# A change to a kernel

A Trainium2 kernel in raw Bass. Each change is traced through the code before it is run; then its result is given, and at the end why.

## The inputs

The reference program's inputs, by name, type and shape:

~~~text
x: float32 [1250, 512]
src: int32 [20000]
dst: int32 [20000]
L0_gnn_Wq: float32 [2, 512, 512]
L0_gnn_bq: float32 [2, 512]
L0_gnn_Wk: float32 [2, 512, 512]
L0_gnn_Wv: float32 [2, 512, 512]
L0_gnn_Wo: float32 [2, 512, 512]
L0_gnn_bo: float32 [2, 512]
L0_gnn_W1: float32 [2, 256, 512]
L0_gnn_b1: float32 [2, 256]
L0_gnn_W2: float32 [2, 512, 256]
L0_gnn_b2: float32 [2, 512]
L0_gnn_g1: float32 [2, 512]
L0_gnn_beta1: float32 [2, 512]
L0_gnn_g2: float32 [2, 512]
L0_gnn_beta2: float32 [2, 512]
L0_gnn_ln_g: float32 [512]
L0_gnn_ln_b: float32 [512]
L0_ffn_and_w1: float32 [160, 160]
L0_ffn_and_b1: float32 [160]
L0_ffn_and_w2: float32 [160, 160]
L0_ffn_and_b2: float32 [160]
L0_ffn_or_w1: float32 [160, 160]
L0_ffn_or_b1: float32 [160]
L0_ffn_or_w2: float32 [160, 160]
L0_ffn_or_b2: float32 [160]
L0_ffn_xor_w1: float32 [160, 160]
L0_ffn_xor_b1: float32 [160]
L0_ffn_xor_w2: float32 [160, 160]
L0_ffn_xor_b2: float32 [160]
~~~

## The kernel

This version passes the check below. Parts that the changes do not touch are left out, as marked.

~~~python
import concourse.bass as bass
from concourse import mybir
from concourse.alu_op_type import AluOpType as ALU
from contextlib import ExitStack
F32 = mybir.dt.float32
F32R = mybir.dt.float32r
BF16 = mybir.dt.bfloat16
F16 = mybir.dt.float16
I32 = mybir.dt.int32
ACT = mybir.ActivationFunctionType
AX = mybir.AxisListType
ds = bass.ds
N, D, H, F, LAYERS, E = 1250, 512, 8, 256, 2, 20000
DH = D // H
EPS = 1e-5
P = 128
NT = 125
TILES = N // NT
DC = D // P
FC = F // P
CHUNKS = [(0, 418), (418, 416), (834, 416)]
EB = 250
BLOCKS = E // EB
GROUP = 2
GN = GROUP * NT
GROUPS = TILES // GROUP
PAIRS = H // 2
NO_EDGE = 1e30
FLOOR = -1e20
GE, ROWS_GE = 160, (0, 1, 44, 45, 46)
RESULT = 64
OPS = ("and", "or", "xor")
def gnn_ffn(nc, x, src, dst, gnn, ffn, out):
    ctx = ExitStack()
    with ctx:
        def sem(name):
            return ctx.enter_context(nc.semaphore(name))
# ... lines 38 to 44 left out
        def place(name, shape, dt, region, offset=0):
            return nc.alloc_sbuf_tensor_at(name, shape, dt, offset=at[region] + offset)
# ... lines 47 to 53 left out
        pb = ctx.enter_context(nc.psum_tensor("banks", [P, 8, 512], F32))
        ident = small("ident", [P, P], F32)
# ... lines 56 to 69 left out
        bias_d = nc.dram_tensor("edge_bias", [N, N], F32, kind="Internal").ap()
        v_d = nc.dram_tensor("values", [N, D], F32, kind="Internal").ap()
        res_d = nc.dram_tensor("residual", [P, DC, N], F32, kind="Internal").ap()
        def f32(ap):
            return ap.bitcast(F32)
# ... lines 75 to 124 left out
        turn = {k: sem("turn_" + k) for k in ("pe", "dve", "act", "pool", "sp")}
        def hold(engine, key, semaphore, value):
            engine.wait_ge(semaphore, value)
            engine.sem_inc(turn[key], 1)
        with nc.Block(no_gpsimd_drain=True) as block:
            @block.sync
            def _(sp):
                sp.dma_start(e_int[:, 0, :], dst.rearrange("(p e) -> p e", e=EB)).then_inc(e_in, 16)
                sp.dma_start(e_int[:, 1, :], src.rearrange("(p e) -> p e", e=EB)).then_inc(e_in, 16)
                xv = x.rearrange("(t p) d -> p t d", p=NT)
                half = TILES // 2
                for k in range(2):
                    sp.dma_start(xs[:, k * half:(k + 1) * half, :], xv[:, k * half:(k + 1) * half, :]).then_inc(x_in[k], 16)
                sp.wait_ge(h_split, TILES)
                sp.dma_start(res_d, t2[:, :, :]).then_inc(res_stored, 16)
                bv = bias_d.rearrange("(t p) s -> p t s", p=NT)
                with sp.Fori(0, TILES) as j:
                    sp.wait_ge(bias_ready, j + 2)
                    sp.dma_start(bv[:, ds(j, 1), :], bias[:, ds(j, 1), :]).then_inc(bias_stored, 16)
                sp.wait_ge(bias_stored, 16 * TILES)
                sp.wait_ge(res_stored, 16)
            @block.gpsimd
            def _(pool):
                nc.gpsimd.memset(ident[:, :], 0.0).then_inc(turn["pool"], 1)
                pool.wait_ge(turn["pool"], 1)
                nc.gpsimd.affine_select(out=ident[:, :], in_=ident[:, :], compare_op=ALU.not_equal, fill=1.0,
                                        base=0, pattern=[[-1, P]], channel_multiplier=1).then_inc(consts, 1)
                nc.gpsimd.iota(tile_lo[:, :], [[NT, TILES]], base=0, channel_multiplier=0,
                               allow_small_or_imprecise_dtypes=True).then_inc(consts, 1)
                nc.gpsimd.iota(tile_hi[:, :], [[NT, TILES]], base=NT, channel_multiplier=0,
                               allow_small_or_imprecise_dtypes=True).then_inc(consts, 1)
                nc.gpsimd.iota(from_front[:, :], [[0, 1]], base=1, channel_multiplier=1,
                               allow_small_or_imprecise_dtypes=True).then_inc(consts, 1)
                nc.gpsimd.iota(from_back[:, :], [[0, 1]], base=BLOCKS, channel_multiplier=-1,
                               allow_small_or_imprecise_dtypes=True).then_inc(consts, 1)
                nc.gpsimd.iota(iota[:, :], [[1, N]], base=0, channel_multiplier=0,
                               allow_small_or_imprecise_dtypes=True).then_inc(consts, 1)
                nc.gpsimd.memset(zeros[:, :], 0.0).then_inc(consts, 1)
                nc.gpsimd.memset(log_bias[:, :], 1e-18).then_inc(consts, 1)
                nc.gpsimd.memset(cut_bias[:, :], NO_EDGE).then_inc(consts, 1)
                nc.gpsimd.memset(beta_in[:, :], 0.0).then_inc(consts, 1)
                nc.gpsimd.memset(peak[:, :, :], FLOOR).then_inc(consts, 1)
                with pool.Fori(0, TILES // 2) as jj:
                    for par in range(2):
                        hold(pool, "pool", log_ready, 2 * jj + par + 1)
                        nc.gpsimd.tensor_tensor(bias[:, ds(2 * jj + par, 1), :], bias[:, ds(2 * jj + par, 1), :],
                                                cut[:, par:par + 1, :], ALU.subtract).then_inc(bias_ready, 1)
            @block.scalar
            def _(act):
                act.wait_ge(ln_asked, 1)
                nc.scalar.activation(ln_w[:, 1, :], ln_w[:, 0, :], ACT.Sqrt).then_inc(ln_root, 1)
                for i in range(TILES):
                    act.wait_ge(h_turned, i + 1)
                    nc.scalar.activation(h_hi[:, :, i * NT:(i + 1) * NT],
                                         pb[:, 6 + i % 2, 0:DC * NT].rearrange("p (c n) -> p c n", c=DC),
                                         ACT.Copy).then_inc(h_hi_ready, 1)
                act.wait_ge(consts, 11)
                act.sem_inc(counts_used, 2)
                act.sem_inc(bias_ready, 1)
                with act.Fori(0, TILES // 2) as jj:
                    for par in range(2):
                        hold(act, "act", counts_ready, 2 * jj + par + 1)
                        hold(act, "act", bias_ready, 2 * jj + 1)
                        nc.scalar.activation(cut[:, par, :], counts[par][:, 0:N], ACT.Relu, bias=cut_bias[:, :],
                                             scale=-NO_EDGE)
                        nc.scalar.activation(bias[:, ds(2 * jj + par, 1), :],
                                             counts[par][:, 0:N].rearrange("p (a n) -> p a n", a=1), ACT.Ln,
                                             bias=log_bias[:, :]).then_inc(log_ready, 1)
                        act.wait_ge(log_ready, 2 * jj + par + 1)
                        act.sem_inc(counts_used, 1)
            @block.vector
            def _(dve):
# ... lines 197 to 232 left out
                for i in range(TILES):
# ... lines 234 to 236 left out
                    nc.vector.tensor_copy(t2[:, :, cols], turned)
                    nc.vector.tensor_tensor(h_lo[:, :, cols], turned, f32(h_hi[:, :, cols]), ALU.subtract).then_inc(h_split, 1)
                dve.wait_ge(table_ready, 1)
                with dve.Fori(0, TILES) as j:
# ... lines 241 to 243 left out
                    with dve.Fori(0, n) as q:
                        for k in range(2):
# ... lines 246 to 248 left out
                            nc.vector.tensor_scalar(onehot_src[:, k, :], iota[:, :],
                                                    e_col[:, 2 + k, ds(first + q, 1)], None, ALU.is_equal).then_inc(onehot_ready, 1)
            @block.tensor
            def _(pe):
                pe.wait_ge(consts, 11)
                pe.wait_ge(e_float, 1)
                for a in range(2):
                    for k in range(2):
                        last = nc.tensor.transpose(pb[0:NT, 6, (2 * a + k) * BLOCKS:(2 * a + k + 1) * BLOCKS],
                                                   e_f[:, a, k * NT:(k + 1) * NT], ident[0:BLOCKS, 0:BLOCKS])
                last.then_inc(e_turned, 1)
                pe.wait_ge(hits_ready, 1)
                nc.tensor.transpose(pb[0:2 * TILES, 7, 0:BLOCKS], hits[:, 0:2, :].rearrange("p a j -> p (a j)"),
                                    ident[0:BLOCKS, 0:BLOCKS]).then_inc(hits_turned, 1)
                pe.wait_ge(reach_ready, 1)
                nc.tensor.matmul(pb[0:1, 7, 256:256 + 2 * TILES], reach[:, :], ident[0:2 * TILES, 0:2 * TILES],
                                 start=True, stop=True).then_inc(span_turned, 1)
                pe.wait_ge(table_ready, 1)
                pe.wait_ge(e_turned, 2)
                for i in range(TILES):
                    pe.wait_ge(h_ready, i + 1)
                    if i >= 2:
                        pe.wait_ge(h_split, i - 1)
                    for c in range(DC):
                        last = nc.tensor.transpose(pb[:, 6 + i % 2, c * NT:(c + 1) * NT], xs[:, i, c * P:(c + 1) * P],
                                                   ident[0:NT, 0:NT])
                    last.then_inc(h_turned, 1)
                pe.sem_inc(onehot_used, 2)
                with pe.Fori(0, TILES // 2) as jj:
                    for par in range(2):
                        n = pe.value_load(table[0:1, 1, ds(2 * jj + par, 1)], min_val=1, max_val=BLOCKS)
                        before = pe.value_load(table[0:1, 2, ds(2 * jj + par, 1)], min_val=0, max_val=TILES * BLOCKS)
                        hold(pe, "pe", counts_used, 2 * jj + par + 1)
                        for s in range(0, N, 512):
                            w = min(512, N - s)
                            nc.tensor.matmul(counts[par][:, s:s + w], zeros[:, 0:NT], zeros[:, 0:w], start=True, stop=True)
                        with pe.Fori(0, n) as q:
                            for k in range(2):
                                hold(pe, "pe", onehot_ready, 2 * (before + q) + k + 1)
                                for s in range(0, N, 512):
                                    w = min(512, N - s)
                                    last = nc.tensor.matmul(counts[par][:, s:s + w], onehot_dst[:, k, 0:NT],
                                                            onehot_src[:, k, s:s + w], start=False, stop=True,
                                                            skip_group_check=True)
                                last.then_inc(onehot_used, 1)
                        hold(pe, "pe", onehot_used, 2 * (before + n) + 2)
                        pe.sem_inc(counts_ready, 1)
# ... lines 296 to 300 left out
        k_lo = place("k_lo", [P, N], F32R, "RL", 37792)
        k_stack = place("k_stack", [P, H * N], F32R, "R2")
        q_t = place("q_t", [P, DC, N], F32, "R3")
        v_stage = place("v_stage", [NT, TILES, D], F32, "RA")
        scores_bias = place("scores_bias", [NT, TILES, N], F32, "RL")
        probs = place("probs", [NT, 4, N], F32, "RP")
        probs_t = place("probs_t", [NT, 2, 2, TILES, GN], F32, "R1")
        v_pair = place("v_pair", [NT, 2, TILES, 2 * DH], F32, "RV")
        q_split = place("q_split", [P, 2, GN], F32R, "R8")
        q_stack = place("q_stack", [P, 2, 2, 2, GN], F32R, "R8", 2016)
        attn = place("attn", [P, DC, N], F32, "RA")
        a_hi = place("a_hi", [P, DC, N], F32R, "R1")
        a_lo = place("a_lo", [P, DC, N], F32R, "R1", 20000)
        wo_hi, wo_lo = (place(f"wo_{s}", [P, DC, D], F32R, "RL", 8192 * i) for i, s in enumerate(("hi", "lo")))
        w1_hi, w1_lo = (place(f"w1_{s}", [P, DC, F], F32R, "RL", 16384 + 4096 * i) for i, s in enumerate(("hi", "lo")))
        w2_hi, w2_lo = (place(f"w2_{s}", [P, FC, D], F32R, "RL", 24576 + 4096 * i) for i, s in enumerate(("hi", "lo")))
        wo_nat = place("wo_nat", [P, DC, D], F32, "RL", 32768)
        w1_nat = place("w1_nat", [P, FC, D], F32, "RL", 40960)
# ... lines 319 to 326 left out
        proj = {k: sem("p_" + k) for k in ("wk", "wq", "wv", "vec", "filled", "hi", "done", "k_stored", "v_stored")}
        bias_in = [sem(f"bias_in{g}") for g in range(GROUPS)]
        v_in = [sem("v_in0"), sem("v_in1")]
        q_in = [sem("q_in0"), sem("q_in1")]
        att = {k: sem("a_" + k) for k in ("q_hi", "q_split", "s_ready", "s_free", "peak", "neg_peak", "exp", "mass", "inv", "probs",
                                          "t_ready", "t_free0", "t_free1", "o_ready", "o_free")}
        oph = {k: sem("o_" + k) for k in ("wo", "w1", "w2", "res", "filled", "hi", "done", "a_hi", "a_lo", "asked", "root",
                                          "t_done", "h1_hi", "h1_lo", "r_hi", "r_lo", "h_hi", "h_lo", "stored", "step")}
# ... lines 335 to 337 left out
        def weight(w, c):
            return w.rearrange("l (c p) i -> p (l c) i", p=P)
        with nc.Fori(0, LAYERS) as layer:
# ... lines 341 to 343 left out
            ring_of = {"wk": 0, "wq": 1, "wv": 0}
            splits = [t for t, j in enumerate(jobs) if j[0] in ("wk", "wq", "wv", "k")]
            last_of = {kind: max(t for t, j in enumerate(jobs) if j[0] == kind) for kind in ("wk", "wq", "wv", "k", "q", "v")}
            with nc.Block(no_gpsimd_drain=True) as block:
                @block.sync
                def _(sp):
                    clear(sp, oph.values())
                    for name, w, t in (("wk", gnn["Wk"], w_nat[0]), ("wq", gnn["Wq"], w_nat[1]), ("wv", gnn["Wv"], w_nat[2])):
                        sp.dma_start(t[:, :, :], weight(w, DC)[:, ds(layer * DC, DC), :]).then_inc(proj[name], 16)
                    for name, col, n in (("bq", BQ, DC), ("bo", BO, DC), ("b2", B2, DC), ("g1", G1, DC), ("beta1", BE1, DC),
                                         ("g2", G2, DC), ("beta2", BE2, DC), ("b1", B1, FC)):
                        with nc.allow_non_contiguous_dma("one column per 128 features"):
                            sp.dma_start(vec[:, col:col + n],
                                         gnn[name].rearrange("l (c p) -> p (l c)", p=P)[:, ds(layer * n, n)]).then_inc(proj["vec"], 16)
                    for c in range(DC):
                        sp.wait_ge(proj["done"], 2 * DC + 3 * (c + 1))
                        for half in range(2):
                            own, other = slice(half * DH, half * DH + DH), slice((1 - half) * DH, (1 - half) * DH + DH)
                            cols = slice((2 * c + half) * N, (2 * c + half + 1) * N)
                            sp.dma_start(f32(k_stack[own, cols]), f32(k_hi[own, :])).then_inc(proj["k_stored"], 16)
                            sp.dma_start(f32(k_stack[other, cols]), f32(k_lo[own, :])).then_inc(proj["k_stored"], 16)
                    sp.wait_ge(proj["done"], len(jobs))
                    sp.dma_start(v_d.rearrange("(t p) d -> p t d", p=NT), v_stage[:, :, :]).then_inc(proj["v_stored"], 16)
                    sp.wait_ge(proj["k_stored"], 64 * DC)
                    sp.wait_ge(proj["v_stored"], 16)
                    sp.wait_ge(proj["vec"], 128)
                @block.tensor
                def _(pe):
                    for t, job in enumerate(jobs):
                        bank = pb[:, t % 8, :]
                        if t >= 8:
                            pe.wait_ge(proj["done"], t - 7)
                        if job[0] in ("wk", "wq", "wv"):
                            i = job[1]
                            nat = w_nat[("wk", "wq", "wv").index(job[0])]
                            if i == 0:
                                pe.wait_ge(proj[job[0]], 16)
                            for c in range(DC):
                                mm = nc.tensor.transpose(bank[:, c * P:(c + 1) * P], nat[:, c, i * P:(i + 1) * P], ident[:, :])
                        else:
                            kind = job[0]
                            pe.wait_ge(proj["done"], last_of["w" + kind] + 1)
                            r = ring_of["w" + kind]
                            terms = ((wt_hi[r], h_hi), (wt_lo[r], h_hi), (wt_hi[r], h_lo))
                            steps = [(i, w, h) for i in range(DC) for w, h in terms]
                            for s, (i, w, h) in enumerate(steps):
                                edge = dict(start=s == 0, stop=s == len(steps) - 1)
                                if kind == "v":
                                    n = job[1]
                                    mm = nc.tensor.matmul(bank[0:NT, 0:D], h[:, i, n * NT:(n + 1) * NT], w[:, i, :], **edge)
                                else:
                                    c, (s0, sn) = job[1], CHUNKS[job[2]]
                                    mm = nc.tensor.matmul(bank[:, 0:sn], w[:, i, c * P:(c + 1) * P], h[:, i, s0:s0 + sn], **edge)
                        mm.then_inc(proj["filled"], 1)
                @block.scalar
                def _(act):
                    for t in splits:
                        job, bank = jobs[t], pb[:, t % 8, :]
                        act.wait_ge(proj["filled"], t + 1)
                        if job[0] == "k":
                            s0, sn = CHUNKS[job[2]]
                            if job[1] and not job[2]:
                                act.wait_ge(proj["k_stored"], 64 * job[1])
                            nc.scalar.activation(k_hi[:, s0:s0 + sn], bank[:, 0:sn], ACT.Copy).then_inc(proj["hi"], 1)
                        else:
                            nc.scalar.activation(wt_hi[ring_of[job[0]]][:, job[1], :], bank, ACT.Copy).then_inc(proj["hi"], 1)
                @block.vector
                def _(dve):
                    dve.wait_ge(proj["vec"], 128)
                    for t, job in enumerate(jobs):
                        bank = pb[:, t % 8, :]
                        if t in splits:
                            dve.wait_ge(proj["hi"], splits.index(t) + 1)
                        else:
                            dve.wait_ge(proj["filled"], t + 1)
                        if job[0] == "k":
                            s0, sn = CHUNKS[job[2]]
                            op = nc.vector.tensor_tensor(k_lo[:, s0:s0 + sn], bank[:, 0:sn], f32(k_hi[:, s0:s0 + sn]), ALU.subtract)
                        elif job[0] == "q":
                            c, (s0, sn) = job[1], CHUNKS[job[2]]
                            op = nc.vector.tensor_scalar(q_t[:, c, s0:s0 + sn], bank[:, 0:sn], vec[:, BQ + c:BQ + c + 1],
                                                         float(DH) ** -0.5, ALU.add, ALU.mult)
                        elif job[0] == "v":
                            op = nc.vector.tensor_copy(v_stage[:, job[1], :], bank[0:NT, :])
                        else:
                            r = ring_of[job[0]]
                            op = nc.vector.tensor_tensor(wt_lo[r][:, job[1], :], bank, f32(wt_hi[r][:, job[1], :]), ALU.subtract)
                        op.then_inc(proj["done"], 1)
            TURNS = PAIRS // 2
            BODY = 2 * GROUPS
            UNITS = 4 * BODY
            PARTS = ((0, 4), (4, 4), (8, 2))
            T_LAG, PV_LAG = 2, 6
            SLOTS = 4 * (BODY - 1) + PV_LAG + 4
            part_engine = (0, 1, 0)
            def unit(u):
                n, k = divmod(u, 4)
                return n, k % 2, k // 2
            def freed(e, parts):
                return sum(part_engine[t % 3] == e for t in range(parts))
            def bring(e, turn_, u, copy):
                for i, (j0, jn) in enumerate(PARTS):
                    if part_engine[i] == e:
                        n, half, tile = unit(u)
                        copy(3 * u + i, probs_t[:, n % 2, half, j0:j0 + jn, tile * NT:(tile + 1) * NT],
                             pb[0:NT, 5 + (3 * u + i) % 2, 0:jn * NT].rearrange("p (j n) -> p j n", j=jn))
            with nc.Block(no_gpsimd_drain=True) as block:
                @block.sync
                def _(sp):
                    clear(sp, proj.values())
                    bv = bias_d.rearrange("(t p) s -> p t s", p=NT)
                    vv = v_d.rearrange("(t p) d -> p t d", p=NT)
                    for g in range(GROUPS):
                        sp.dma_start(scores_bias[:, g * GROUP:(g + 1) * GROUP, :], bv[:, g * GROUP:(g + 1) * GROUP, :]).then_inc(bias_in[g], 16)
                    for s in q_in:
                        sp.sem_inc(s, 1)
                    with sp.Fori(0, TURNS) as turn_:
                        for ci in range(2):
                            hold(sp, "sp", att["o_free"], turn_ * BODY + 1)
                            sp.dma_start(v_pair[:, ci, :, :], vv[:, :, ds((2 * turn_ + ci) * 2 * DH, 2 * DH)]).then_inc(v_in[ci], 16)
                        for n in range(BODY):
                            hold(sp, "sp", att["q_split"], turn_ * BODY + n + 1)
                            hold(sp, "sp", att["s_free"], 5 + turn_ * 3 * UNITS + 12 * max(n - 1, 0))
                            for half in range(2):
                                own = slice(half * DH, half * DH + DH)
                                for to in (slice(0, DH), slice(DH, 2 * DH)):
                                    sp.dma_start(f32(q_stack[to, n % 2, half, :, :]), f32(q_split[own, :, :])).then_inc(q_in[n % 2], 16)
                    sp.wait_ge(att["o_free"], 1 + TURNS * BODY)
                @block.gpsimd
                def _(pool):
                    with pool.Fori(0, TURNS) as turn_:
                        def split(n):
                            c, g = 2 * turn_ + n // GROUPS, n % GROUPS
                            if n >= 1:
                                hold(pool, "pool", q_in[(n - 1) % 2], 64 * (turn_ * GROUPS + (n - 1) // 2 + 1) + 1)
                            else:
                                hold(pool, "pool", q_in[(BODY - 1) % 2], 64 * turn_ * GROUPS + 1)
                            qv = q_t[:, :, :].rearrange("p c n -> p (c n)")[:, ds(c * N + g * GN, GN)]
                            nc.gpsimd.tensor_copy(q_split[:, 0, :], qv).then_inc(att["q_hi"], 1)
                            hold(pool, "pool", att["q_hi"], turn_ * BODY + n + 1)
                            nc.gpsimd.tensor_tensor(q_split[:, 1, :], qv, f32(q_split[:, 0, :]), ALU.subtract).then_inc(att["q_split"], 1)
                        split(0)
                        for u in range(UNITS):
                            if u % 4 == 0 and u // 4 + 1 < BODY:
                                split(u // 4 + 1)
                            hold(pool, "pool", att["inv"], turn_ * UNITS + u + 1)
                            nc.gpsimd.tensor_scalar(probs[:, u % 4, :], probs[:, u % 4, :], mass_inv[:, u % 4:u % 4 + 1], 1.0,
                                                    ALU.mult, ALU.mult).then_inc(att["probs"], 1)
                @block.tensor
                def _(pe):
                    with pe.Fori(0, TURNS) as turn_:
                        for slot in range(SLOTS):
                            if slot < UNITS:
                                n, half, tile = unit(slot)
                                if slot % 4 == 0:
                                    pe.wait_ge(q_in[n % 2], 64 * (turn_ * GROUPS + n // 2 + 1) + 1)
                                head = 2 * (2 * turn_ + n // GROUPS) + half
                                for i, (s0, sn) in enumerate(CHUNKS):
                                    t = 3 * slot + i
                                    pe.wait_ge(att["s_free"], turn_ * 3 * UNITS + t + 1)
                                    for part in range(2):
                                        mm = nc.tensor.matmul(pb[0:NT, t % 5, 0:sn],
                                                              q_stack[:, n % 2, half, part, tile * NT:(tile + 1) * NT],
                                                              k_stack[:, ds(head * N + s0, sn)], start=part == 0, stop=part == 1)
                                    mm.then_inc(att["s_ready"], 1)
                            u = slot - T_LAG
                            if 0 <= u < UNITS:
                                pe.wait_ge(att["probs"], turn_ * UNITS + u + 1)
                                for i, (j0, jn) in enumerate(PARTS):
                                    t = 3 * u + i
                                    if t >= 2:
                                        e = part_engine[(t - 2) % 3]
                                        pe.wait_ge(att[f"t_free{e}"], turn_ * freed(e, 3 * UNITS) + freed(e, t - 1))
                                    for j in range(jn):
                                        mm = nc.tensor.transpose(pb[0:NT, 5 + t % 2, j * NT:(j + 1) * NT],
                                                                 probs[:, u % 4, (j0 + j) * NT:(j0 + j + 1) * NT], ident[0:NT, 0:NT])
                                    mm.then_inc(att["t_ready"], 1)
                            n, piece = divmod(slot - PV_LAG, 4)
                            if slot >= PV_LAG:
                                if piece == 0:
                                    for e in range(2):
                                        pe.wait_ge(att[f"t_free{e}"], turn_ * freed(e, 3 * UNITS) + freed(e, 12 * (n + 1)))
                                    pe.wait_ge(att["o_free"], turn_ * BODY + n + 1)
                                    pe.wait_ge(v_in[n // GROUPS], 16 * (turn_ + 1))
                                for k in range(5 * piece, 5 * piece + 5):
                                    j, half = divmod(k, 2)
                                    mm = nc.tensor.matmul(pb[half * DH:(half + 1) * DH, 7, 0:GN],
                                                          v_pair[:, n // GROUPS, j, half * DH:(half + 1) * DH],
                                                          probs_t[:, n % 2, half, j, :], start=j == 0, stop=j == TILES - 1)
                                if piece == 3:
                                    mm.then_inc(att["o_ready"], 1)
                @block.scalar
                def _(act):
                    act.sem_inc(att["o_free"], 1)
                    with act.Fori(0, TURNS) as turn_:
                        def copy(t, to, of):
                            act.wait_ge(att["t_ready"], turn_ * 3 * UNITS + t + 1)
                            nc.scalar.activation(to, of, ACT.Copy).then_inc(att["t_free0"], 1)
                        def out_of(n):
                            hold(act, "act", att["o_ready"], turn_ * BODY + n + 1)
                            c, g = 2 * turn_ + n // GROUPS, n % GROUPS
                            nc.scalar.activation(attn[:, :, :].rearrange("p c n -> p (c n)")[:, ds(c * N + g * GN, GN)],
                                                 pb[:, 7, 0:GN], ACT.Copy).then_inc(att["o_free"], 1)
                        for slot in range(SLOTS + 1):
                            u = slot - T_LAG
                            if 0 <= u < UNITS:
                                bring(0, turn_, u, copy)
                            n, piece = divmod(slot - PV_LAG - 4, 4)
                            if n >= 0 and piece == 0:
                                out_of(n)
                            if slot < UNITS:
                                act.wait_ge(att["neg_peak"], turn_ * UNITS + slot + 1)
                                nc.scalar.activation(probs[:, slot % 4, :], probs[:, slot % 4, :], ACT.Exp,
                                                     bias=neg_peak[:, slot % 4:slot % 4 + 1],
                                                     accum_out=mass[:, slot % 4:slot % 4 + 1]).then_inc(att["exp"], 1)
                @block.vector
                def _(dve):
                    dve.sem_inc(att["s_free"], 5)
                    for g in range(GROUPS):
                        dve.wait_ge(bias_in[g], 16)
                    with dve.Fori(0, TURNS) as turn_:
                        def copy(t, to, of):
                            dve.wait_ge(att["t_ready"], turn_ * 3 * UNITS + t + 1)
                            nc.vector.tensor_copy(to, of).then_inc(att["t_free1"], 1)
                        for slot in range(UNITS + T_LAG):
                            if slot < UNITS:
                                n, half, tile = unit(slot)
                                for i, (s0, sn) in enumerate(CHUNKS):
                                    t = 3 * slot + i
                                    hold(dve, "dve", att["s_ready"], turn_ * 3 * UNITS + t + 1)
                                    nc.vector.tensor_tensor_reduce(
                                        out=probs[:, slot % 4, s0:s0 + sn], in0=pb[0:NT, t % 5, 0:sn],
                                        in1=scores_bias[:, (n % GROUPS) * GROUP + tile, s0:s0 + sn], scale=1.0, scalar=-3e38,
                                        op0=ALU.add, op1=ALU.max, accum_out=peak[:, slot % 4, i:i + 1]).then_inc(att["s_free"], 1)
                                dve.wait_ge(att["s_free"], 5 + turn_ * 3 * UNITS + 3 * slot + 3)
                                nc.vector.tensor_reduce(neg_peak[:, slot % 4:slot % 4 + 1], peak[:, slot % 4, :], AX.X, ALU.max,
                                                        negate=True).then_inc(att["neg_peak"], 1)
                            u = slot - 1
                            if 0 <= u < UNITS:
                                dve.wait_ge(att["exp"], turn_ * UNITS + u + 1)
                                nc.vector.tensor_scalar(mass[:, u % 4:u % 4 + 1], mass[:, u % 4:u % 4 + 1], 1e-16, None, ALU.add).then_inc(att["mass"], 1)
                                dve.wait_ge(att["mass"], turn_ * UNITS + u + 1)
                                nc.vector.reciprocal(mass_inv[:, u % 4:u % 4 + 1], mass[:, u % 4:u % 4 + 1]).then_inc(att["inv"], 1)
                            u = slot - T_LAG
                            if 0 <= u < UNITS:
                                bring(1, turn_, u, copy)
            ojobs = ([("wo", i) for i in range(DC)] + [("w1", i) for i in range(2)] + [("w2", i) for i in range(2)]
                     + [("o", c, n) for c in range(DC) for n in range(3)] + [("f", c, n) for c in range(FC) for n in range(3)]
                     + [("g", c, n) for c in range(DC) for n in range(3)])
            def weight_part(kind, i):
                if kind == "w1":
                    return tuple(w[:, 2 * i:2 * i + 2, :].rearrange("p a b -> p (a b)") for w in (w1_hi, w1_lo))
                return tuple(w[:, i, :] for w in ((wo_hi, wo_lo) if kind == "wo" else (w2_hi, w2_lo)))
            with nc.Block(no_gpsimd_drain=True) as block:
                @block.sync
                def _(sp):
                    clear(sp, [*att.values(), *bias_in, *v_in, *q_in])
                    sp.dma_start(wo_nat[:, :, :], weight(gnn["Wo"], DC)[:, ds(layer * DC, DC), :]).then_inc(oph["wo"], 16)
                    sp.dma_start(w1_nat[:, :, :], weight(gnn["W1"], FC)[:, ds(layer * FC, FC), :]).then_inc(oph["w1"], 16)
                    sp.dma_start(w2_nat[:, :, :], weight(gnn["W2"], DC)[:, ds(layer * DC, DC), :]).then_inc(oph["w2"], 16)
                    sp.dma_start(resid[:, :, :], res_d).then_inc(oph["res"], 16)
                    sp.wait_ge(oph["t_done"], 2 * DC)
                    sp.wait_ge(oph["res"], 16)
                    sp.dma_start(res_d, t2[:, :, :]).then_inc(oph["stored"], 16)
                    sp.wait_ge(oph["stored"], 16)
                @block.tensor
                def _(pe):
                    for t, job in enumerate(ojobs):
                        bank = pb[:, t % 8, :]
                        kind, i = job[0], job[1]
                        if t >= 8:
                            pe.wait_ge(oph["done"], t - 7)
                        if kind in ("wo", "w2"):
                            nat = wo_nat if kind == "wo" else w2_nat
                            if i == 0:
                                pe.wait_ge(oph[kind], 16)
                            for c in range(DC):
                                mm = nc.tensor.transpose(bank[:, c * P:(c + 1) * P], nat[:, c, i * P:(i + 1) * P], ident[:, :])
                        elif kind == "w1":
                            if i == 0:
                                pe.wait_ge(oph[kind], 16)
                            for k in range(2):
                                for c in range(FC):
                                    mm = nc.tensor.transpose(bank[:, k * F + c * P:k * F + (c + 1) * P],
                                                             w1_nat[:, c, (2 * i + k) * P:(2 * i + k + 1) * P], ident[:, :])
                        else:
                            s0, sn = CHUNKS[job[2]]
                            hi, lo, whi, wlo, depth = {"o": (a_hi, a_lo, wo_hi, wo_lo, DC), "f": (h1_hi, h1_lo, w1_hi, w1_lo, DC),
                                                       "g": (r_hi, r_lo, w2_hi, w2_lo, FC)}[kind]
                            if kind == "o":
                                pe.wait_ge(oph["a_lo"], DC)
                                pe.wait_ge(oph["done"], 8)
                            elif kind == "f":
                                pe.wait_ge(oph["h1_lo"], DC)
                            else:
                                pe.wait_ge(oph["r_lo"], 3 * FC)
                            steps = [(k, w, h) for k in range(depth) for w, h in ((whi, hi), (wlo, hi), (whi, lo))]
                            for s, (k, w, h) in enumerate(steps):
                                mm = nc.tensor.matmul(bank[:, 0:sn], w[:, k, i * P:(i + 1) * P], h[:, k, s0:s0 + sn],
                                                      start=s == 0, stop=s == len(steps) - 1)
                        mm.then_inc(oph["filled"], 1)
                @block.scalar
                def _(act):
                    for c in range(DC):
                        nc.scalar.activation(a_hi[:, c, :], attn[:, c, :], ACT.Copy).then_inc(oph["a_hi"], 1)
                    def weights(t):
                        kind, i = ojobs[t]
                        act.wait_ge(oph["filled"], t + 1)
                        to = weight_part(kind, i)[0]
                        nc.scalar.activation(to, pb[:, t % 8, :], ACT.Copy).then_inc(oph["hi"], 1)
                    def norm(k, hi, t, beta):
                        for c in range(DC):
                            act.wait_ge(oph["asked"], k * DC + c + 1)
                            nc.scalar.activation(tiny[:, 1:2], tiny[:, 0:1], ACT.Sqrt).then_inc(oph["root"], 1)
                            act.wait_ge(oph["t_done"], k * DC + c + 1)
                            nc.scalar.activation(hi[:, c, :], t[:, c, :], ACT.Identity,
                                                 bias=vec[:, beta + c:beta + c + 1]).then_inc(oph["h1_hi" if k == 0 else "h_hi"], 1)
                    for t in range(8):
                        weights(t)
                    norm(0, h1_hi, t1, BE1)
                    for t, job in enumerate(ojobs):
                        if job[0] == "f":
                            c, (s0, sn) = job[1], CHUNKS[job[2]]
                            act.wait_ge(oph["filled"], t + 1)
                            nc.scalar.activation(r_hi[:, c, s0:s0 + sn], pb[:, t % 8, 0:sn], ACT.Relu,
                                                 bias=vec[:, B1 + c:B1 + c + 1]).then_inc(oph["r_hi"], 1)
                    norm(1, h_hi, t2, BE2)
                @block.vector
                def _(dve):
# ... lines 673 to 685 left out
                    def residual(kind, k, y, old, gain, beta, hi, lo, hi_sem, lo_sem):
                        for t, job in enumerate(ojobs):
                            if job[0] != kind:
                                continue
                            c, (s0, sn) = job[1], CHUNKS[job[2]]
                            dve.wait_ge(oph["filled"], t + 1)
                            nc.vector.scalar_tensor_tensor(y[:, c, s0:s0 + sn], pb[:, t % 8, 0:sn], shift[:, k, c:c + 1],
                                                           old[:, c, s0:s0 + sn], ALU.add, ALU.add).then_inc(oph["done"], 1)
                            dve.wait_ge(oph["done"], t + 1)
                            link(nc.vector.bn_stats(stats[:, job[2], :], y[:, c, s0:s0 + sn]))
                            if job[2] != 2:
                                continue
# ... lines 698 to 707 left out
                    n = 0
                    for t, job in enumerate(ojobs):
                        if job[0] == "f":
                            c, (s0, sn) = job[1], CHUNKS[job[2]]
                            n += 1
                            dve.wait_ge(oph["r_hi"], n)
                            nc.vector.tensor_scalar(r_full[:, c, s0:s0 + sn], pb[:, t % 8, 0:sn], vec[:, B1 + c:B1 + c + 1], 0.0,
                                                    ALU.add, ALU.max).then_inc(oph["done"], 1)
                            dve.wait_ge(oph["done"], t + 1)
                            nc.vector.tensor_tensor(r_lo[:, c, s0:s0 + sn], r_full[:, c, s0:s0 + sn],
                                                    f32(r_hi[:, c, s0:s0 + sn]), ALU.subtract).then_inc(oph["r_lo"], 1)
                    residual("g", 1, t2, t1, G2, BE2, h_hi, h_lo, "h_hi", "h_lo")
        ROWS = 2 * TILES
        NF = len(ROWS_GE) + 1
        HID = 3 * GE
# ... lines 723 to 750 left out
        with nc.Block(no_gpsimd_drain=True) as block:
            @block.sync
            def _(sp):
                sp.dma_start(x_res[:, :, :], x.rearrange("(t p) d -> p t d", p=NT)).then_inc(fin["x"], 16)
                one = lambda v: v.rearrange("(a n) -> a n", a=1)
                sp.dma_start(row[:, 0:D], one(gnn["ln_g"])).then_inc(fin["row"], 16)
                sp.dma_start(row[:, D:2 * D], one(gnn["ln_b"])).then_inc(fin["row"], 16)
                for o, name in enumerate(OPS):
                    w1, b1, w2, b2 = (ffn[name + s] for s in ("_w1", "_b1", "_w2", "_b2"))
                    cols = slice(o * GE, (o + 1) * GE)
                    with nc.allow_non_contiguous_dma("one column of w2"):
                        sp.dma_start(row[:, 2 * D + o * GE:2 * D + (o + 1) * GE], w2[:, RESULT:RESULT + 1].rearrange("n a -> a n")).then_inc(fin["row"], 16)
                    sp.dma_start(row[:, 2 * D + HID + o:2 * D + HID + o + 1], one(b2)[:, RESULT:RESULT + 1]).then_inc(fin["row"], 16)
                    sp.dma_start(w_in[0:2, cols], w1[0:2, :]).then_inc(fin["w"], 16)
                    sp.dma_start(w_in[2:5, cols], w1[44:47, :]).then_inc(fin["w"], 16)
                    sp.dma_start(w_in[5:6, cols], one(b1)).then_inc(fin["w"], 16)
                sp.wait_ge(fin["w_split"], 2)
                sp.wait_ge(fin["consts"], 1)
                for k, part in enumerate((w_in_hi, w_in_lo, w_in_hi, w_in_lo)):
                    sp.dma_start(f32(w_all[k * NF:(k + 1) * NF, :]), f32(part[:, :])).then_inc(fin["w_all"], 16)
                ov = out.rearrange("(t p) d -> p t d", p=NT)
                sp.wait_ge(fin["out"], TILES)
                sp.dma_start(ov, xl[:, :, :]).then_inc(fin["stored"], 16)
                sp.wait_ge(fin["stored"], 16)
            @block.gpsimd
            def _(pool):
                nc.gpsimd.memset(f32(w_all[:, :]), 0.0).then_inc(fin["consts"], 1)
                nc.gpsimd.memset(feats[:, :, :], 0.0).then_inc(fin["consts"], 1)
                nc.gpsimd.iota(ramp[:, :, :], [[0, 4], [-1, 16]], base=16, channel_multiplier=0,
                               allow_small_or_imprecise_dtypes=True).then_inc(fin["consts"], 1)
                nc.gpsimd.iota(steps16[:, :], [[1, 16]], base=0, channel_multiplier=0,
                               allow_small_or_imprecise_dtypes=True).then_inc(fin["consts"], 1)
                pool.wait_ge(fin["row"], 16 * 8)
                nc.gpsimd.partition_broadcast(rows[:, :], row[:, :], channels=P).then_inc(fin["row_all"], 1)
                pool.wait_ge(fin["row_all"], 1)
                for i in range(TILES):
                    pool.wait_ge(fin["scaled"], i + 1)
                    nc.gpsimd.tensor_tensor(g_nat[:, i, :], g_nat[:, i, :], rows[0:NT, 0:D], ALU.mult).then_inc(fin["gained"], 1)
            @block.scalar
            def _(act):
                for i in range(TILES):
                    act.wait_ge(fin["turned"], i + 1)
                    nc.scalar.activation(g_nat[:, i, :], pb[0:NT, i % 8, :], ACT.Copy).then_inc(fin["g"], 1)
                for k in range(2):
                    act.wait_ge(fin["asked"], k + 1)
                    nc.scalar.activation(f_w[:, 1, :], f_w[:, 0, :], ACT.Sqrt).then_inc(fin["root"], 1)
                for i in range(ROWS // 4):
                    act.wait_ge(fin["ft"], i + 1)
                    nc.scalar.activation(feats_t[:, 4 * i:4 * i + 4, 0:NT], pb[:, i, 0:4 * NT].rearrange("p (a n) -> p a n", a=4),
                                         ACT.Copy).then_inc(fin["ft_in"], 1)
            @block.tensor
            def _(pe):
                for i in range(TILES):
                    if i == 0:
                        pe.wait_ge(fin["h"], DC)
                    if i >= 8:
                        pe.wait_ge(fin["g"], i - 7)
                    for c in range(DC):
                        mm = nc.tensor.transpose(pb[0:NT, i % 8, c * P:(c + 1) * P], t2[:, c, i * NT:(i + 1) * NT], ident[:, :])
                    mm.then_inc(fin["turned"], 1)
                pe.wait_ge(fin["feats"], 1)
                for i in range(ROWS // 4):
                    for k in range(4):
                        mm = nc.tensor.transpose(pb[:, i, k * NT:(k + 1) * NT], feats[:, 4 * i + k, :], ident[0:NT, 0:NT])
                    mm.then_inc(fin["ft"], 1)
                pe.wait_ge(fin["w_all"], 64)
                pe.wait_ge(fin["ft_in"], ROWS // 4)
                for r in range(ROWS):
                    if r >= 8:
                        pe.wait_ge(fin["hid_used"], r - 7)
                    nc.tensor.matmul(pb[0:NT, r % 8, 0:HID], feats_t[:, r, 0:NT], w_all[:, :], start=True, stop=True).then_inc(fin["hid"], 1)
            @block.vector
            def _(dve):
# ... lines 824 to 877 left out
                for r in range(ROWS):
# ... lines 879 to 881 left out
                    for o in range(3):
                        cols = slice(o * GE, (o + 1) * GE)
                        last = nc.vector.scalar_tensor_tensor(hidden[:, r % 4, cols], pb[0:NT, r % 8, cols], 0.0,
                                                              rows[0:NT, 2 * D + o * GE:2 * D + (o + 1) * GE], ALU.max, ALU.mult,
                                                              accum_out=ysum[:, r // 2, r % 2, o:o + 1])
                    last.then_inc(fin["hid_used"], 1)
                dve.wait_ge(fin["hid_used"], ROWS)
                for o in range(3):
# ... lines 890 to 908 left out
GNN = ("Wq", "bq", "Wk", "Wv", "Wo", "bo", "W1", "b1", "W2", "b2", "g1", "beta1", "g2", "beta2", "ln_g", "ln_b")
def kernel(**inputs):
# ... lines 911 to 915 left out
    for name, value in inputs.items():
        a = np.ascontiguousarray(value)
        arrays["in_" + name] = a
        aps[name] = nc.dram_tensor("in_" + name, a.shape, mybir.dt.from_np(a.dtype), kind="ExternalInput").ap()
    out = nc.dram_tensor("out", (N, D), F32, kind="ExternalOutput").ap()
# ... lines 921 to 925 left out
~~~

## The check

Each version is built for the chip and then run in the instruction-level simulator with its race detector on. The run must end, and the outputs must be finite and agree with the reference within bounds. A version can fail by a data race, a semaphore race, a deadlock, NaN or inf, wrong values, a read of memory that it has not written, or a refusal by the build. The simulator fills memory that was never written with NaN and refuses most reads of bytes that still belong to an earlier tile.

## Change 1, to the kernel above

~~~diff
--- before.py
+++ after.py
@@ -433,7 +433,7 @@
             BODY = 2 * GROUPS
             UNITS = 4 * BODY
             PARTS = ((0, 4), (4, 4), (8, 2))
-            T_LAG, PV_LAG = 2, 6
+            T_LAG, PV_LAG = 3, 7
             SLOTS = 4 * (BODY - 1) + PV_LAG + 4
             part_engine = (0, 1, 0)
             def unit(u):
@@ -492,46 +492,53 @@
                 @block.tensor
                 def _(pe):
                     with pe.Fori(0, TURNS) as turn_:
+                        def scores(slot, i):
+                            n, half, tile = unit(slot)
+                            if slot % 4 == 0 and i == 0:
+                                pe.wait_ge(q_in[n % 2], 64 * (turn_ * GROUPS + n // 2 + 1) + 1)
+                            head = 2 * (2 * turn_ + n // GROUPS) + half
+                            (s0, sn), t = CHUNKS[i], 3 * slot + i
+                            pe.wait_ge(att["s_free"], turn_ * 3 * UNITS + t + 1)
+                            for part in range(2):
+                                mm = nc.tensor.matmul(pb[0:NT, t % 5, 0:sn],
+                                                      q_stack[:, n % 2, half, part, tile * NT:(tile + 1) * NT],
+                                                      k_stack[:, ds(head * N + s0, sn)], start=part == 0, stop=part == 1)
+                            mm.then_inc(att["s_ready"], 1)
+                        def turned(u, i):
+                            if i == 0:
+                                pe.wait_ge(att["probs"], turn_ * UNITS + u + 1)
+                            (j0, jn), t = PARTS[i], 3 * u + i
+                            if t >= 2:
+                                e = part_engine[(t - 2) % 3]
+                                pe.wait_ge(att[f"t_free{e}"], turn_ * freed(e, 3 * UNITS) + freed(e, t - 1))
+                            for j in range(jn):
+                                mm = nc.tensor.transpose(pb[0:NT, 5 + t % 2, j * NT:(j + 1) * NT],
+                                                         probs[:, u % 4, (j0 + j) * NT:(j0 + j + 1) * NT], ident[0:NT, 0:NT])
+                            mm.then_inc(att["t_ready"], 1)
+                        def values(n, steps, last):
+                            if steps[0] == 0:
+                                for e in range(2):
+                                    pe.wait_ge(att[f"t_free{e}"], turn_ * freed(e, 3 * UNITS) + freed(e, 12 * (n + 1)))
+                                pe.wait_ge(att["o_free"], turn_ * BODY + n + 1)
+                                pe.wait_ge(v_in[n // GROUPS], 16 * (turn_ + 1))
+                            for k in steps:
+                                j, half = divmod(k, 2)
+                                mm = nc.tensor.matmul(pb[half * DH:(half + 1) * DH, 7, 0:GN],
+                                                      v_pair[:, n // GROUPS, j, half * DH:(half + 1) * DH],
+                                                      probs_t[:, n % 2, half, j, :], start=j == 0, stop=j == TILES - 1)
+                            if last:
+                                mm.then_inc(att["o_ready"], 1)
                         for slot in range(SLOTS):
-                            if slot < UNITS:
-                                n, half, tile = unit(slot)
-                                if slot % 4 == 0:
-                                    pe.wait_ge(q_in[n % 2], 64 * (turn_ * GROUPS + n // 2 + 1) + 1)
-                                head = 2 * (2 * turn_ + n // GROUPS) + half
-                                for i, (s0, sn) in enumerate(CHUNKS):
-                                    t = 3 * slot + i
-                                    pe.wait_ge(att["s_free"], turn_ * 3 * UNITS + t + 1)
-                                    for part in range(2):
-                                        mm = nc.tensor.matmul(pb[0:NT, t % 5, 0:sn],
-                                                              q_stack[:, n % 2, half, part, tile * NT:(tile + 1) * NT],
-                                                              k_stack[:, ds(head * N + s0, sn)], start=part == 0, stop=part == 1)
-                                    mm.then_inc(att["s_ready"], 1)
                             u = slot - T_LAG
-                            if 0 <= u < UNITS:
-                                pe.wait_ge(att["probs"], turn_ * UNITS + u + 1)
-                                for i, (j0, jn) in enumerate(PARTS):
-                                    t = 3 * u + i
-                                    if t >= 2:
-                                        e = part_engine[(t - 2) % 3]
-                                        pe.wait_ge(att[f"t_free{e}"], turn_ * freed(e, 3 * UNITS) + freed(e, t - 1))
-                                    for j in range(jn):
-                                        mm = nc.tensor.transpose(pb[0:NT, 5 + t % 2, j * NT:(j + 1) * NT],
-                                                                 probs[:, u % 4, (j0 + j) * NT:(j0 + j + 1) * NT], ident[0:NT, 0:NT])
-                                    mm.then_inc(att["t_ready"], 1)
                             n, piece = divmod(slot - PV_LAG, 4)
-                            if slot >= PV_LAG:
-                                if piece == 0:
-                                    for e in range(2):
-                                        pe.wait_ge(att[f"t_free{e}"], turn_ * freed(e, 3 * UNITS) + freed(e, 12 * (n + 1)))
-                                    pe.wait_ge(att["o_free"], turn_ * BODY + n + 1)
-                                    pe.wait_ge(v_in[n // GROUPS], 16 * (turn_ + 1))
-                                for k in range(5 * piece, 5 * piece + 5):
-                                    j, half = divmod(k, 2)
-                                    mm = nc.tensor.matmul(pb[half * DH:(half + 1) * DH, 7, 0:GN],
-                                                          v_pair[:, n // GROUPS, j, half * DH:(half + 1) * DH],
-                                                          probs_t[:, n % 2, half, j, :], start=j == 0, stop=j == TILES - 1)
-                                if piece == 3:
-                                    mm.then_inc(att["o_ready"], 1)
+                            for i in range(3):
+                                if slot < UNITS:
+                                    scores(slot, i)
+                                if 0 <= u < UNITS:
+                                    turned(u, i)
+                                if slot >= PV_LAG and i:
+                                    k0 = 5 * piece + 2 * (i - 1)
+                                    values(n, range(k0, k0 + i + 1), piece == 3 and i == 2)
                 @block.scalar
                 def _(act):
                     act.sem_inc(att["o_free"], 1)
~~~

### Trace

1. The diff in order.
   - `T_LAG, PV_LAG = 3, 7` shifts the transposes and the value products by one slot on tensor, scalar and vector. `SLOTS` becomes 4*9+7+4 = 47. It touches the `probs` ring (4), the `probs_t` ring (2), PSUM banks 5 to 7 and the `att` semaphores.
   - New `scores(slot, i)`: banks t%5, `q_in`, `s_free`, `s_ready`.
   - New `turned(u, i)`: banks 5+t%2, `probs`, `t_free0/1`, `t_ready`.
   - New `values(n, steps, last)`: bank 7, `t_free0/1`, `o_free`, `v_in`, `o_ready`.
   - The slot loop now interleaves them: for each i, scores, then turned, then values when i is 1 or 2. Scalar and vector code is textually unchanged.

2. Constants and bounds. BODY = 10, UNITS = 40.
   - Scalar runs slots 0 to 47, with u = slot-3 covering 0 to 39 and `out_of(n)` at slot 4n+11, the last at 47 (n = 9).
   - Vector runs slots 0 to 42, so its last `bring` is unit 39.
   - Tensor's last values slot is 46: 46-7 = 39, piece 3 of n = 9.
   - All counts meet.

3. Steps of the value product. Piece 0, i=1 gives k0 = 0, `range(0, 2)`; i=2 gives k0 = 2, `range(2, 5)`. That is five per piece; piece 3 ends with k = 15..19, and `last` is true only there. `steps[0] == 0` holds only for piece 0, i=1, so the waits run once per n. Halves j=0 and j=9 carry start and stop as before. The halves lie in partitions 0-63 and 64-127 of bank 7, different quadrants, so one half's start does not clear the other's bits.

4. Does the larger lag let vector overwrite a `probs` slot still being transposed? At slot s vector writes `probs[:, s % 4, ...]`, last read by `turned(s-4, *)`. Its third part is issued in tensor slot s-1 at i=2, before `scores(s, 0)`. Vector waits `att["s_ready"]` at 3s+1, set by that later matmul. The Trainium skill's TensorE page states that MATMULs start and complete in program order, and that its transposes are MATMULs. Example: s = 4 waits for 13, after t = 2 of unit 0. This is ordered.

5. Is `probs_t` overwritten early? Unit 4n is copied into `n % 2` after `turned(4n, 0)` in tensor slot 4n+3. The last read of n-2 is in slot 4(n-2)+10 = 4n+2, i=2. The `t_ready` increment follows that read in tensor order, so the copy cannot precede it.

6. Do the small rings survive? `mass_inv[u%4]` is rewritten by vector at slot u+1. Pool's read for u-4 precedes `probs` u-3, hence `t_ready` of unit u-4, which vector awaited in its `bring` at slot u-1. `neg_peak` of slot s-4 was consumed by exp s-4, awaited at vector slot s-3. `mass` is read by vector before the `neg_peak` that lets scalar write it again. All closed.

7. Score and transpose waits in early slots. `scores(s, 2)` needs `s_free` 3s+3 in the first trip, which with the initial 5 means vector has finished t = 3s-3, in its slot s-1. Vector's earlier `bring` there, at the end of slot s-2, is unit s-5, already transposed in tensor slot s-2. `turned(u, 1)` needs scalar's copy of part 2 of unit u-1, made at scalar slot u+2. `turned(u, 2)` needs scalar's copy of part 0 of unit u at scalar slot u+3, available after `turned(u, 0)`. No cycle among these.

8. Does `values` wait for something that needs a later tensor instruction? First, n = 0, tensor slot 7, i=1: `t_free0` ≥ freed(0, 12) = 8 and `t_free1` ≥ 4, meaning units 0 to 3, brought by slot 6. `o_free` ≥ 1 is met by `act.sem_inc(att["o_free"], 1)`. It passes.

9. Next, n = 1, tensor slot 11 (11-7 = 4, piece 0). The new order is:
   - i=0: scores(11, 0), turned(8, 0) with t = 24.
   - i=1: scores(11, 1), turned(8, 1) with t = 25, then `values(1, range(0, 2), ...)`, which waits `pe.wait_ge(att["o_free"], turn_ * BODY + n + 1)`, that is 2 in the first trip.
   - i=2: scores(11, 2), turned(8, 2) with t = 26, then the rest.

   `o_free` gains its second count only from `out_of(0)`, whose activation ends in `.then_inc(att["o_free"], 1)`.

10. Where does scalar run `out_of(0)`? At slot 11, since 11-7-4 = 0. Within that slot `bring(0, turn_, u, copy)` comes first, with u = 8. With `part_engine = (0, 1, 0)` it copies parts 0 and 2. Part 2 has t = 26 and waits `act.wait_ge(att["t_ready"], turn_ * 3 * UNITS + t + 1)`, value 27.

    `t_ready` reaches 27 only from the last transpose of turned(8, 2). Tensor issues that after the `o_free` ≥ 2 wait of step 9. Tensor waits for scalar's `out_of(0)`; scalar waits for tensor's `turned(8, 2)`, and each block is one in-order instruction stream.

11. Can either side be released otherwise? Before the first trip the printed increments of `o_free` are the single initial one on scalar; SP only waits on it. `t_ready` is incremented only in `turned`, and stops at 26. Reordering inside tensor pulls only weight loads ahead, never a MATMUL past a wait. The removed code issued all three parts of unit 8's transposes before the `o_free` wait, so that `bring` could finish and `out_of(0)` follow. The interleaving put the wait between parts 1 and 2. The cycle follows.

12. Remaining places. `q_in` is awaited at i=0 of each fourth slot, before the first read of that `q_stack` slot, as before. `head`, `t` and bank indices are the same formulas. Operands and partitions are unchanged, and no space grows. `clear` is left out and does not bear on an increment inside this block.

13. Weighing: rings, counts and accumulation hold. The mutual wait in tensor slot 11 and scalar slot 11 of the first trip does not depend on timing. Nothing found before it races, and the outputs are not yet written then. The forecast is a deadlock: tensor held on `o_free` at 2, scalar held on `t_ready` at 27.

Verdict before the run: it deadlocks (chance of passing: 3 in 100).

### Result

The version deadlocked.

~~~text
DeadlockException: Deadlock detected!
simulate(): machine quiescent with 6 timeline(s) still parked — deadlock:
  Core 0: PE waits for ACT, ACT waits for PE.
  The program has branches, so an instruction said to be still to come may never run.
  Core 0: PE is stuck at I-2580 (EventSemaphore, just before kernel.py:526): a_o_free (Sem163) is 1 and must be >= 2. ACT I-3932 (EventSemaphore) adds 1 on each pass of its loop, and ACT is stuck in that loop at I-4059; 10 more instructions would add to it.
  Core 0: ACT is stuck at I-4059 (Activation, kernel.py:548): a_t_ready (Sem159) is 26 and must be >= 27. PE I-2243 (Matmult, kernel.py:515) adds 1 on each pass of its loop, and PE is stuck in that loop at I-2580; 119 more instructions would add to it.
  Core 0: PL is stuck at I-1870 (EventSemaphore, just before kernel.py:490): a_inv (Sem157) is 10 and must be >= 11. DVE I-4604 (Reciprocal, kernel.py:593) adds 1 on each pass of its loop, and DVE is stuck in that loop at I-4839; 39 more instructions would add to it.
  Core 0: SP is stuck at I-1656 (EventSemaphore, just before kernel.py:470): a_q_split (Sem150) is 4 and must be >= 5. PL I-1758 (TensorTensor, kernel.py:484) adds 1 on each pass of its loop, and PL is stuck in that loop at I-1870; 9 more instructions would add to it.
  Core 0: DVE is stuck at I-4839 (EventSemaphore, just before kernel.py:581): a_s_ready (Sem151) is 35 and must be >= 36. PE I-2157 (Matmult, kernel.py:503) adds 1 on each pass of its loop, and PE is stuck in that loop at I-2580; 119 more instructions would add to it.
~~~

## Trying a fix

Steps 9 to 11 found this fault. PE at I-2580 is `values(1, ...)`, with a_o_free 1 of 2; ACT at I-4059 is the part 2 copy of unit 8, with a_t_ready 26 of 27. The repair must let scalar run `out_of(n)` before copying unit 4n+8; its `o_ready` count already comes in tensor slot 4n+10.

~~~diff
--- before.py
+++ after.py
@@ -553,10 +553,10 @@
                                                  pb[:, 7, 0:GN], ACT.Copy).then_inc(att["o_free"], 1)
                         for slot in range(SLOTS + 1):
+                            n, piece = divmod(slot - PV_LAG - 4, 4)
+                            if n >= 0 and piece == 0:
+                                out_of(n)
                             u = slot - T_LAG
                             if 0 <= u < UNITS:
                                 bring(0, turn_, u, copy)
-                            n, piece = divmod(slot - PV_LAG - 4, 4)
-                            if n >= 0 and piece == 0:
-                                out_of(n)
                             if slot < UNITS:
                                 act.wait_ge(att["neg_peak"], turn_ * UNITS + slot + 1)
~~~

At scalar slot 11, `out_of(0)` needs only `o_ready` 1 from tensor slot 10, whose waits need scalar copies no later than slot 10. It then gives `o_free` 2, so tensor can issue `turned(8, 2)` and scalar can copy it. The same holds for every n and both trips. Counts, buffers and space stay the same. The remaining risk is a race in the larger lag that the deadlock hid; the ring orderings recounted from the code make that unlikely. Chance of passing: 91 in 100.

The patched version passed the check.

The run confirms that the check passes with the wait cycle cured; a chip has not run the patched version. The part 0 copy of that scalar slot now comes after `out_of(n)` as well; only the part 2 copy had to.

"The repair must let scalar run `out_of(n)`" first is too strong: tensor could also place `values` and its waits after `turned(u, 2)`. For n = 8 and 9 no unit 4n+8 exists.

## Why change 1 failed

The rule comes from the code: two in-order streams hang when each waits for an increment that stands later in the other. Before the change, the slot's last transpose stood ahead of the `o_free` wait, so scalar could finish `bring` and reach `out_of`. A chip would hang as well, since its queues follow the same program order and nothing else increments either semaphore; not run.

The trace in hindsight. Steps 9 to 11 decided it.

The failing run stopped in slot 11 and could not settle the ring checks of steps 4 to 6 beyond it. The patched version kept both lags and the interleaving, ran to the end, and no race was reported. Step 12 names `clear` as left out and rests nothing on it.

To carry over. When a wait is moved between parts of one slot's work on an in-order engine, check whether the increment it needs stands, on the other engine, behind a wait for the parts that now come after it.
